# A change to a kernel

A Trainium2 kernel in raw Bass. Each change is traced through the code before it is run; then its result is given, and at the end why.

## The inputs

From the reference program:

~~~python
kernel_name = 'mk_adaln_ffn_d2_seqx_r4_7b3b1c'
~~~

The reference program's inputs, by name, type and shape:

~~~text
x: float32 [2, 1024, 256]
cond_64: float32 [2, 64]
mask_BxS_bf1: bool [2, 1024]
L0_cond_wt: float32 [8, 256]
L0_cond_wg: float32 [8, 64]
L0_cond_w_gate: float32 [8, 256, 128]
L0_cond_w_up: float32 [8, 256, 128]
L0_cond_w_down: float32 [8, 128, 256]
L0_cond_sw_gate: float32 [256, 256]
L0_cond_sw_up: float32 [256, 256]
L0_cond_sw_down: float32 [256, 256]
L0_ffn_router_w: float32 [8, 256]
L0_ffn_expert_gate: float32 [8, 256, 512]
L0_ffn_expert_up: float32 [8, 256, 512]
L0_ffn_expert_down: float32 [8, 512, 256]
L0_ffn_shared_gate: float32 [256, 512]
L0_ffn_shared_up: float32 [256, 512]
L0_ffn_shared_down: float32 [512, 256]
L1_cond_g_norm: float32 [256]
L1_cond_Wq: float32 [256, 1024]
L1_cond_Wkv: float32 [256, 128]
L1_cond_q_scale: float32 [64]
L1_cond_k_scale: float32 [64]
L1_cond_null_attn_bias: float32 [16]
L1_cond_w0: float32 [1, 256]
L1_cond_b0: float32 [256]
L1_cond_g0: float32 [256]
L1_cond_w1: float32 [256, 256]
L1_cond_b1: float32 [256]
L1_cond_g1: float32 [256]
L1_cond_w2: float32 [256, 16]
L1_cond_b2: float32 [16]
L1_cond_Wout: float32 [1024, 256]
L1_cond_g_out: float32 [256]
L1_ffn_Wr: float32 [256, 8]
L1_ffn_W1: float32 [8, 256, 1024]
L1_ffn_W2: float32 [8, 1024, 256]
~~~

## The kernel

This version passes the check below. Parts that the changes do not touch are left out, as marked.

~~~python
import numpy as np
import concourse.bass as bass
# ... lines 3 to 8 stand in the diff
U32 = mybir.dt.uint32
ALU = mybir.AluOpType
ACT = mybir.ActivationFunctionType
AX = mybir.AxisListType.X
P = 128
BATCH, SEQ, D = 2, 1024, 256
TOK = BATCH * SEQ
KT = D // P
NT = TOK // P
BLK = 512
NB = TOK // BLK
TPB = BLK // P
E = 8
HEADS, DH = 16, 64
NCH = HEADS * DH // P
NQ = SEQ // P
HG = 4
NHG = HEADS // HG
UNITS = NQ * NHG
# ... lines 28 to 31 left out
LROW = P - 1 + SEQ
PAR = {}
_at = 0
for _n, _w in (("w0", 2), ("b0", 2), ("g0", 2), ("b1", 2), ("g1", 2), ("gn", 2), ("go", 2), ("qs", 1),
               ("ks", 1), ("nk", 1), ("nab", 16), ("nv", 1), ("b2", 1)):
# ... lines 37 to 41 left out
MOE = [dict(mt=1, sh=2, pair=True, top=2), dict(mt=4, sh=4, pair=True, top=1),
       dict(mt=8, sh=0, pair=False, top=2)]
NBLK = [TOK * m["top"] // SB + E - 1 for m in MOE[:2]]
ETILES = (3, 2)
assert sum(ETILES) * P == CAP
SLOTS = [NBLK[0] * SB, NBLK[1] * SB, E * CAP]
NTAB = max(NBLK) + 1
# ... lines 49 to 55 stand in the diff
    blocks = NBLK[l] if l < 2 else E * len(ETILES)
    return NB * MOE[l]["sh"] + blocks * MOE[l]["mt"]
def build(nc, A):
    ctx = ExitStack()
    with ctx:
        def sb(name, shape, dt=F32):
            return ctx.enter_context(nc.sbuf_tensor(name, shape, dt))
        def sem(name):
            return ctx.enter_context(nc.semaphore(name))
        xT = sb("xT", [P, KT, TOK])
        cst = sb("cst", [P, C_END])
        par = sb("par", [P, PAR_END])
        wbuf = [sb(f"wbuf{i}", [P, 4096]) for i in range(2)]
        wsh = sb("wsh", [P, 3072])
# ... lines 70 to 82 stand in the diff
        bits = sb("bits", [P, BITS // 2 * STEP], I32)
        put_i = sb("put_i", [P, 2 * NT], U32)
        get_i = sb("get_i", [P, 2 * NT], U32)
        btab = sb("btab", [P, NTAB], I32)
        ps = ctx.enter_context(nc.psum_tensor("ps", [P, 8 * BLK], F32))
        def bank(i, n=BLK):
            return ps[:, i * BLK:i * BLK + n]
# ... lines 90 to 113 left out
        cmpb = sb("cmpb", [P, P], BF16)
        cmpc = sb("cmpc", [P, (STEP - 1) * P], BF16)
        stdc, rstd = [sm(928, 4), sm(1136, 4)], [sm(932, 4), sm(1140, 4)]
        qs8, knull, kn1, kn2 = sm(936, 1), sm(937, 2), sm(939, 1), sm(940, 1)
# ... lines 118 to 126 left out
        vsel = sm(1216, 2 * HEADS)
        pnull = sb("pnull", [P, BATCH * NQ * HEADS])
        yT = TA[:, 0:KT * TOK].rearrange("p (k t) -> p k t", k=KT)
        aT = TA[:, KT * TOK:2 * KT * TOK].rearrange("p (k t) -> p k t", k=KT)
# ... lines 131 to 137 left out
        zrow = PB[:, 6912:6912 + D]
        ablk = [TA[:, 12288:16384].rearrange("p (c t) -> p c t", c=NCH),
                PB[:, 4096:8192].rearrange("p (c t) -> p c t", c=NCH)]
# ... lines 141 to 145 left out
        lnb = [lout, wsh[:, 0:1024].rearrange("p (k t) -> p k t", k=KT)]
# ... lines 147 to 149 left out
        lrow = PB[0:HEADS, 5664:5664 + LROW]
        qraw = [wbuf[0][:, c * BLK:(c + 1) * BLK] for c in range(8)] + [wbuf[1][:, c * BLK:(c + 1) * BLK] for c in (0, 5, 6, 7)]
        qsq = [wbuf[1][:, (1 + i) * BLK:(2 + i) * BLK] for i in range(2)]
        qout = [wbuf[1][:, (3 + i) * BLK:(4 + i) * BLK] for i in range(2)]
        wqk = PB[:, 4096:4096 + KT * 9 * P].rearrange("p (k m) -> p k m", k=KT)
        wv = PB[:, 6400:6400 + KT * DH].rearrange("p (k m) -> p k m", k=KT)
        bsel = PB[0:18, 6528:6528 + 9 * P]
# ... lines 157 to 162 stand in the diff
        pnT = wsh[:, 768:1024]
# ... lines 164 to 170 stand in the diff
                for l in range(3)]
        ys_d = [nc.dram_tensor(f"slots_out{l}", (SLOTS[l], D), F32, kind="Internal").ap() for l in range(3)]
        p_d = nc.dram_tensor("null_prob", (HEADS, TOK), F32, kind="Internal").ap()
        pr_d = nc.dram_tensor("null_share", (HEADS, TOK), F32, kind="Internal").ap()
        r_d = nc.dram_tensor("attn_rden", (HEADS, TOK), F32, kind="Internal").ap()
        const_in = sem("const_in")
        relw_in = sem("relw_in")
        wsh_in = sem("wsh_in")
        ln_src, ln_mean, ln_xc, ln_sq = sem("ln_src"), sem("ln_mean"), sem("ln_xc"), sem("ln_sq")
        ln_var, ln_std, ln_rstd, ln_bc, ln_out = (sem("ln_var"), sem("ln_std"), sem("ln_rstd"), sem("ln_bc"),
                                                  sem("ln_out"))
        silu_done, w1_done, w2_done, rows_done, rows_out = (sem("silu_done"), sem("w1_done"), sem("w2_done"),
                                                            sem("rows_done"), sem("rows_out"))
        logits_done, top_diff, top_exp = sem("logits_done"), sem("top_diff"), sem("top_exp")
        ge_ready, ge_count = sem("ge_ready"), sem("ge_count")
        tie_ready, tie_count = sem("tie_ready"), sem("tie_count")
        rank_ready, rank_count = sem("rank_ready"), sem("rank_count")
        score_done, rows_in, zeroed = sem("score_done"), sem("rows_in"), sem("zeroed")
        M = []
        for l in range(3):
# ... lines 191 to 195 left out
            M.append({n: sem(f"m{l}_{n}") for n in names})
        got_in = [sem(f"got_in{i}") for i in range(RING)]
        GOT = [16 * (NT // RING) * sum(m["top"] for m in MOE[:l]) for l in range(3)]
        dchain, cap_chain, att_chain = sem("dve_chain"), sem("cap_chain"), sem("att_chain")
        q_sqfree, q_tr, q_rnT = sem("q_sqfree"), sem("q_tr"), sem("q_rnT")
        pool_init = sem("pool_init")
        qkv_w_in, wout_in = sem("qkv_w_in"), sem("wout_in")
        q_mm, q_copied, q_sq, q_n2, q_std, q_rn, q_rb, q_norm = (
            sem("q_mm"), sem("q_copied"), sem("q_sq"), sem("q_n2"), sem("q_std"), sem("q_rn"), sem("q_rb"),
            sem("q_norm"))
        q_out = [sem("q_out0"), sem("q_out1")]
        v_mm, v_done, lrev_done = sem("v_mm"), sem("v_done"), sem("lrev_done")
        nk_sq, nk_mm, nk_std, nk_done = sem("nk_sq"), sem("nk_mm"), sem("nk_std"), sem("nk_done")
# ... lines 209 to 223 stand in the diff
        LN_REL, LN_QKV, LN_PROJ = 0, 4, 8
        def lane(i):
            return i % 2 if i < LN_QKV else 0
        class Blocks:
            def __init__(self, l):
                if l < 2:
                    self.nw = (4, 2)[l]
                    self.blocks = [dict(nt=SB // P, w=i, row=i * SB, fresh=True) for i in range(self.nw)]
                    self.turns, self.rest = divmod(NBLK[l], self.nw)
# ... lines 233 to 241 left out
        def wslot(l, w):
            return wbuf[w // 2][:, w % 2 * 2048:(w % 2 + 1) * 2048] if l == 0 else wbuf[w]
# ... lines 244 to 248 left out
        for qt in range(NQ):
            EV.append(_e)
            _e += NHG * 2 * len(groups(qt))
        EV_B = _e
        TR_B = 2 * EV_B
        def tr_index(u, h, g):
            qt, hg = divmod(u, NHG)
            n = len(groups(qt))
            return 2 * EV[qt] + (hg * HG + h) * n + g
        TB = (4, 5, 2, 3, 0, 1)
        def tr_bank(u, h, g):
            return TB[(h * len(groups(u // NHG)) + g) % len(TB)]
        def ev_engine(u, h, g):
            return (h * len(groups(u // NHG)) + g) % 2
        def ev_index(u, h, g):
            qt, hg = divmod(u, NHG)
            n = len(groups(qt))
            return EV[qt] + hg * 2 * n + (h * n + g) // 2
# ... lines 267 to 269 left out
        def _(sp):
            def zero_slots(l):
                n = SLOTS[l] // P
                sp.dma_start(xs_d[l][0:SLOTS[l], :].rearrange("(p n) d -> p n d", n=n),
                             zrow.unsqueeze(1).broadcast_to((P, n, D))).then_inc(zeroed, 16)
# ... lines 275 to 283 left out
            def shared_weights(l):
                sp.dma_start(wsh[:, 0:wcols(MOE[l]["sh"], True)], A[f"wsh{l}"]).then_inc(wsh_in, 16)
            def blocks(l):
                m, bl, src, mt, ss = M[l], BL[l], A[f"wexp{l}"], MOE[l]["mt"], NB * MOE[l]["sh"]
                ncol = wcols(mt, MOE[l]["pair"])
                def weights(it, k):
                    w = k % bl.n if l < 2 else bl.blocks[k]["w"]
                    if l < 2:
                        ex = sp.value_load(btab[0:1, bass.ds(it * bl.n + k, 1)], min_val=0, max_val=E - 1)
                    else:
                        ex = it * 2 + w
                    sp.dma_start(wslot(l, w)[:, 0:ncol], src[bass.ds(ex, 1)].rearrange("a p n -> (a p) n"))\
                      .then_inc(m[f"w{w}"], 16)
                def load(it, k):
                    b = bl.blocks[k]
                    sp.dma_start(rin[k % 2][:, 0:b["nt"], :],
                                 xs_d[l][bass.ds(it * bl.rows_turn + b["row"], b["nt"] * P), :]
# ... lines 301 to 323 left out
                if l < 2:
                    for k in range(2, bl.n):
                        step(first, k, k)
                    with sp.Fori(1, bl.turns) as it:
# ... lines 328 to 331 left out
                else:
# ... lines 333 to 335 left out
                    with sp.Fori(1, bl.turns) as it:
# ... lines 337 to 348 left out
                sp.dma_start(dst, src).then_inc(qkv_w_in, 16)
            sp.wait_ge(M[1]["acc"], NB)
            for h in range(HEADS):
                sp.dma_start(TA[:, h * SEQ:(h + 1) * SEQ],
                             bass.AP(l_d.tensor, h * LROW, [[1, P], [1, SEQ]])).then_inc(toep_in, 16)
            for b in range(NB):
# ... lines 355 to 370 stand in the diff
                for u in range(UNITS):
                    qt, hg = divmod(u, NHG)
                    if hg == 0 and 1 <= qt < NQ - 1:
                        sp.wait_ge(sim_done, (b * UNITS + qt * NHG) * HG)
                        load_q(qt + 1)
                    sp.wait_ge(o_copied, b * UNITS + u + 1)
                    sp.dma_start(o_d[:, hg * 2:hg * 2 + 2, bass.ds(b * SEQ + qt * P, P)], obuf[u % 2][:, :, :])\
                      .then_inc(o_out[u % 2], 16)
                    sp.dma_start(d_d[hg * HG:(hg + 1) * HG, bass.ds(b * SEQ + qt * P, P)],
                                 dbuf[u % 2][DH:DH + 1, :].rearrange("a (h q) -> a h q", h=HG))\
                      .then_inc(o_out[u % 2], 16)
                for i in range(2):
                    sp.wait_ge(o_out[i], (b + 1) * (UNITS * 16))
# ... lines 384 to 386 left out
            def load_scale(b):
                for par_ in range(2):
                    for j in range(2):
                        sp.dma_start(rden[j][par_ * 64:par_ * 64 + 64, :, :],
                                     bass.AP(r_d.tensor, (par_ + 8 * j) * TOK + b * BLK,
                                             [[0, 64], [2 * TOK, 4], [1, BLK]])).then_inc(scale_in, 16)
            sp.dma_start(dcmp, d_d.rearrange("h (a t) -> (h a) t", a=8)).then_inc(den_in, 16)
            sp.wait_ge(pn_cp, 1)
# ... lines 395 to 410 stand in the diff
                    load_ab(b)
                if b:
                    sp.wait_ge(ab_scaled, b)
                load_scale(b)
            sp.wait_ge(proj_mm, NB)
            blocks(2)
# ... lines 417 to 420 left out
        def _(pe):
            mm = nc.tensor.matmul
            def mean_pe(i, src):
                pe.wait_ge(ln_src, i + 1)
                for k in range(KT):
                    last = mm(bank(3 * lane(i)), meanm, src[:, k, :], start=(k == 0), stop=(k == KT - 1))
                last.then_inc(ln_mean, 1)
            def var_pe(i):
                pe.wait_ge(ln_sq, i + 1)
                for t in range(TPB):
                    for k in range(KT):
                        last = mm(bank(3 * lane(i) + 1)[:, t:t + 1], sq[lane(i)][:, k, t * P:(t + 1) * P], meanm[:, 0:1],
                                  start=(k == 0), stop=(k == KT - 1))
                last.then_inc(ln_var, 1)
            def spread_pe(i):
                pe.wait_ge(ln_rstd, i + 1)
                for t in range(TPB):
                    last = mm(bank(3 * lane(i) + 2)[:, t * P:(t + 1) * P],
                              rstd[lane(i)][:, t:t + 1].broadcast_to((P, P)), ident, start=True, stop=True)
                last.then_inc(ln_bc, 1)
            def relpos_pe(r):
                n = r // 4
                for b in range(2):
# ... lines 444 to 450 left out
                    elif n == 0:
                        pe.wait_ge(silu_done, b + 1)
                        for mt_ in range(KT):
                            for k in range(KT):
                                last = mm(bank(3 * b + 2 * mt_), w1sb[:, k * D + mt_ * P:k * D + (mt_ + 1) * P],
                                          louts[b][:, k, :], start=(k == 0), stop=(k == KT - 1))
                        last.then_inc(w1_done, 1)
                    else:
                        pe.wait_ge(silu_done, 2 + b + 1)
                        for k in range(KT):
                            last = mm(bank(3 * b + 1)[0:HEADS, :], w2sb[:, k * HEADS:(k + 1) * HEADS], louts[b][:, k, :],
# ... lines 462 to 467 left out
            def logits_pe(l, src):
                for t in range(NT):
                    o = bank(7)[:, t * E:(t + 1) * E]
                    for k in range(KT):
                        last = mm(o, src[:, k, t * P:(t + 1) * P], wrt[:, (l * KT + k) * E:(l * KT + k + 1) * E],
                                  start=(k == 0), stop=(k == KT - 1 and l > 0))
                    if l == 0:
                        b = t * P // SEQ
                        last = mm(o, cond[0:64, b:b + 1].broadcast_to((64, P)), wg[0:64, :], start=False, stop=True)
                last.then_inc(logits_done, 1)
            def ranks_pe(l, n):
                for i in range(2):
                    pe.wait_ge(rank_ready, n * 2 + i + 1)
                    mm(bank(7)[:, 0:P], ones_bf[:, :] if i == 0 else tri_bf[:, :], cmpb[:, :], start=True, stop=True)\
# ... lines 482 to 522 left out
            def blocks_pe(l):
# ... lines 524 to 563 left out
                base = NB * MOE[l]["sh"]
# ... lines 565 to 590 left out
            mm(bank(5)[:, 0:1], b64, kn1, start=True, stop=True).then_inc(nk_mm, 1)
# ... lines 592 to 603 left out
            def n2_mm(b, c):
                pe.wait_ge(q_sq, b * 9 + c + 1)
                for t in range(TPB):
                    o = bank(5)[:, (t * 9 + c) * 2:(t * 9 + c) * 2 + 2]
                    last = mm(o, qsq[c % 2][:, t * P:(t + 1) * P], sel2, start=True, stop=True)
                last.then_inc(q_n2 if c == 8 else q_sqfree, 1)
            def spread_norm(b, c):
# ... lines 611 to 615 left out
                mm(bank(6 + n % 2), bsel[:, c * P:(c + 1) * P], rnT, start=True, stop=True).then_inc(q_rb, 1)
# ... lines 617 to 621 left out
            for b in range(NB):
                pe.wait_ge(ln_out, LN_QKV + b + 1)
                nxt = LN_QKV + b + 1
                for c in range(9):
# ... lines 626 to 631 left out
                    for k in range(KT):
                        last = mm(bank(3 + n % 2), wqk[:, k, c * P:(c + 1) * P], (lrev if c == 8 else lnb[b % 2])[:, k, :],
# ... lines 634 to 654 left out
                for t in range(TPB):
                    for k in range(KT):
                        last = mm(bank(1)[:, t * DH:(t + 1) * DH], lrev[:, k, t * P:(t + 1) * P], wv[:, k, :],
# ... lines 658 to 663 left out
            pe.wait_ge(nk_done, 2)
            with pe.Fori(0, BATCH) as b:
                ub = b * UNITS
                def left(u, banks):
                    last = {}
                    for h in range(HG):
                        for g in range(len(groups(u // NHG))):
                            if tr_bank(u, h, g) in banks:
                                last[ev_engine(u, h, g)] = ev_index(u, h, g) + 1
                    for e in sorted(last):
                        pe.wait_ge(evac[e], b * EV_B + last[e])
# ... lines 675 to 684 stand in the diff
                        if u * HG + h >= 2:
# ... lines 686 to 697 stand in the diff
                for u in range(UNITS):
                    qt, hg = divmod(u, NHG)
                    n = 0
                    done = []
                    for h in range(HG):
                        pe.wait_ge(exp_done, (ub + u) * HG + h + 1)
                        for g, (k0, k1) in enumerate(groups(qt)):
# ... lines 705 to 707 left out
                            if n == 2:
                                pe.wait_ge(added, (ub + u + 1) * HG)
# ... lines 710 to 715 left out
                    if u + 1 < UNITS:
                        sims(u + 1)
                    for e in range(2):
                        pe.wait_ge(evac[e], b * EV_B + EV[qt] + (hg + 1) * 2 * len(groups(qt)))
                    if u >= 1:
                        pe.wait_ge(o_copied, ub + u)
                    for kt in range(qt + 1):
                        last = mm(bank(6)[0:DH + 1, :], vcur[:, (NQ - 1 - qt + kt) * (DH + 1):(NQ - qt + kt) * (DH + 1)],
                           probT[:, kt, :, :].rearrange("p h q -> p (h q)"), start=(kt == 0), stop=(kt == qt))
                    last.then_inc(av_done, 1)
            pe.wait_ge(pn_done, BATCH * UNITS)
            for b in range(BATCH):
                last = nc.tensor.transpose(bank(0)[:, b * P:(b + 1) * P], pnull[:, b * P:(b + 1) * P], ident)
            last.then_inc(pn_tr, 1)
            pe.wait_ge(wout_in, 16)
            for c in range(NCH):
                last = mm(bank(1)[0:HEADS, 0:D], vsel[:, HEADS - 2 - 2 * c:2 * HEADS - 2 - 2 * c], wout[:, c, :],
                          start=(c == 0), stop=(c == NCH - 1))
# ... lines 734 to 740 stand in the diff
                for k in range(KT):
                    o = bank(3 + 2 * (b % 2) + k)
                    mm(o, wnull[:, k * P:(k + 1) * P], prT[:, b * BLK:(b + 1) * BLK], start=True, stop=False)
                    for c in range(NCH):
                        last = mm(o, wout[:, c, k * P:(k + 1) * P], ablk[b % 2][:, c, :],
                                  start=False, stop=(c == NCH - 1))
# ... lines 747 to 757 left out
            with pe.Fori(0, BITS // 2) as i:
                pe.wait_ge(ge_ready, i + 1)
                mm(bank(7)[:, 0:(STEP - 1) * P], ones_bf[:, :], cmpc[:, :], start=True, stop=True).then_inc(ge_count, 1)
            for i in range(3):
                pe.wait_ge(tie_ready, i + 1)
                mm(bank(7)[:, 0:P], ones_bf[:, :] if i < 2 else tri_bf[:, :], cmpb[:, :], start=True, stop=True)\
# ... lines 764 to 768 left out
        def _(act):
# ... lines 770 to 779 left out
            def rows_act(l):
# ... lines 781 to 783 left out
                for t in range(NT):
                    act.wait_ge(m["rowt"], t // 2 + 1)
                    src = ps[:, (4 + t // 2 % 2) * BLK + (t % 2) * D:(4 + t // 2 % 2) * BLK + (t % 2) * D + D]
# ... lines 787 to 791 left out
            def moe_act(l):
# ... lines 793 to 808 left out
                with act.Fori(0, bl.turns) as it:
# ... lines 810 to 861 left out
            with act.Fori(0, BATCH) as b:
                ub = b * UNITS
                def exps(u):
                    qt, hg = divmod(u, NHG)
                    for h in range(HG):
                        act.wait_ge(added, (ub + u) * HG + h + 1)
                        fn(prob[h][:, 0:(qt + 1) * P], prob[h][:, 0:(qt + 1) * P], ACT.Exp,
                           bias=negm[:, (u % 2) * 4 + h:(u % 2) * 4 + h + 1]).then_inc(exp_done, 1)
                    act.wait_ge(dn_done, ub + u + 1)
                    fn(pnull[:, bass.ds(b * (NQ * HEADS) + (qt * HEADS + hg * HG), HG)], dn, ACT.Exp).then_inc(pn_done, 1)
                exps(0)
                for u in range(UNITS):
                    qt, hg = divmod(u, NHG)
                    for h in range(HG):
# ... lines 876 to 881 left out
                    if u + 1 < UNITS:
                        exps(u + 1)
            act.wait_ge(pn_tr, 1)
            fn(pnT, bank(0)[:, 0:BATCH * P], ACT.Copy).then_inc(pn_cp, 1)
            act.wait_ge(wn_mm, 1)
            fn(wnull, bank(1)[0:HEADS, 0:D], ACT.Copy).then_inc(wn_cp, 1)
# ... lines 888 to 897 left out
        def _(pool):
# ... lines 899 to 902 left out
            def put_rows(l):
# ... lines 904 to 908 left out
                for t in range(NT):
                    if l:
                        pool.wait_ge(m["rows"], t + 1)
                    for c in range(MOE[l]["top"]):
                        nc.gpsimd.indirect_dma_start(
                            out=xs_d[l][:, :], out_offset=bass.IndirectOffsetOnAxis(ap=put_i[:, c * NT + t:c * NT + t + 1], axis=0),
                            in_=rows[:, t, :], in_offset=None).then_inc(m["put"], 16)
            def store_blocks(l):
                m, bl = M[l], BL[l]
                pool.sem_inc(m["yfree"], 2)
                def store(it, k):
                    b = bl.blocks[k]
                    pool.wait_ge(m["yrow"], it * bl.n + k + 1)
                    nc.gpsimd.dma_start(ys_d[l][bass.ds(it * bl.rows_turn + b["row"], b["nt"] * P), :]
# ... lines 923 to 926 left out
                with pool.Fori(0, bl.turns) as it:
# ... lines 928 to 931 left out
            def get_rows(l):
                m = M[l]
                for t in range(NT):
                    if t >= RING:
                        pool.wait_ge(m["mixt"], t - RING + 1)
                    for c in range(MOE[l]["top"]):
                        nc.gpsimd.indirect_dma_start(
                            out=got[t % RING][c], out_offset=None, in_=ys_d[l][:, :],
                            in_offset=bass.IndirectOffsetOnAxis(ap=get_i[:, c * NT + t:c * NT + t + 1], axis=0))\
                            .then_inc(got_in[t % RING], 16)
            for l in range(2):
                put_rows(l)
                store_blocks(l)
                get_rows(l)
            for b in range(NB):
                pool.wait_ge(ln_out, LN_QKV + b + 1)
# ... lines 948 to 953 stand in the diff
        @block.vector
        def _(dve):
            v = nc.vector
            chain = [0]
            def link(ins):
                chain[0] += 1
                ins.then_inc(dchain, 1)
                dve.wait_ge(dchain, chain[0])
            def center_dve(i, src):
# ... lines 963 to 965 left out
                v.tensor_tensor(xc[lane(i)], src, bank(3 * lane(i)).unsqueeze(1).broadcast_to((P, KT, BLK)), ALU.subtract)\
# ... lines 967 to 981 left out
            def relpos_dve(r):
                n = r // 4
                for b in range(2):
                    i = LN_REL + 2 * n + b
                    if r < 0:
                        for k in range(KT):
                            last = v.tensor_scalar(lsrcs[b][:, k, :], posr[:, b * BLK:(b + 1) * BLK], pr("w0", k), pr("b0", k),
                                                   ALU.mult, ALU.add)
# ... lines 990 to 996 left out
                    elif n == 0:
                        dve.wait_ge(w1_done, b + 1)
                        for k in range(KT):
                            last = v.tensor_scalar(lsrcs[b][:, k, :], bank(3 * b + 2 * k), pr("b1", k), None, ALU.add)
                        last.then_inc(ln_src, 1)
                    else:
                        dve.wait_ge(w2_done, b + 1)
                        v.tensor_scalar(lrow[:, P - 1 + b * BLK:P - 1 + (b + 1) * BLK], bank(3 * b + 1)[0:HEADS, :],
                                        par[0:HEADS, PAR["b2"][0]:PAR["b2"][1]], None, ALU.add).then_inc(rows_done, 1)
# ... lines 1006 to 1008 left out
            def bt(x):
                return x.unsqueeze(2).broadcast_to((P, NT, E))
            def be(x):
                return x.unsqueeze(1).broadcast_to((P, NT, E))
# ... lines 1013 to 1018 left out
            def second(first, tmp):
                link(v.scalar_tensor_tensor(out=tmp, in0=first, scalar=NEG, in1=L, op0=ALU.mult, op1=ALU.add))
            def route(l):
# ... lines 1022 to 1028 left out
                if l == 0:
                    v.tensor_tensor(Zc, M2, M1, ALU.subtract).then_inc(top_diff, 1)
# ... lines 1031 to 1041 left out
                else:
                    v.tensor_tensor(t3(R4), L3, bt(M1), ALU.subtract).then_inc(top_diff, 1)
# ... lines 1044 to 1098 left out
            def slots(l):
                if l == 1:
                    v.tensor_copy(cmpb[:, :], R1).then_inc(rank_ready, 1)
                elif l == 0:
                    v.tensor_tensor(cmpb[:, :], R1, R2, ALU.add).then_inc(rank_ready, 1)
# ... lines 1104 to 1143 left out
            def shared_dve(l, acc):
                m, sh = M[l], MOE[l]["sh"]
                def add(n):
# ... lines 1147 to 1151 left out
                    else:
                        v.tensor_tensor(a, a, y, ALU.add).then_inc(m["yacc"], 1)
# ... lines 1154 to 1172 left out
            def blocks_dve(l):
                m, bl, mt, pair = M[l], BL[l], MOE[l]["mt"], MOE[l]["pair"]
                def turn(it, n0, s0, nblk):
# ... lines 1176 to 1182 left out
                    def give_out(k):
# ... lines 1184 to 1186 left out
                        if bl.blocks[k]["nt"] == 3:
                            v.tensor_copy(yrow[o][:, 2, :], bank(2, D))
                        v.tensor_copy(yrow[o][:, 0:2, :], ps[:, 4 * BLK:6 * BLK]
                                      .rearrange("p (t d) -> p t d", t=2)[:, :, 0:D]).then_inc(m["yrow"], 1)
# ... lines 1191 to 1202 left out
                base = NB * MOE[l]["sh"]
                with dve.Fori(0, bl.turns) as it:
                    turn(it, it * bl.n, it * (bl.n * mt) + base, bl.n)
                if bl.rest:
                    turn(bl.turns, bl.turns * bl.n, bl.turns * bl.n * mt + base, bl.rest)
            def mix_dve(l, acc):
                m, top = M[l], MOE[l]["top"]
                def add(b):
                    dve.wait_ge(m["mixt"], (b + 1) * TPB)
                    a = acc[:, :, b * BLK:(b + 1) * BLK]
                    v.tensor_tensor(a, a, ps[:, mix_bank(l, b) * BLK:(mix_bank(l, b) + 2) * BLK]
                                    .rearrange("p (k t) -> p k t", k=KT), ALU.add).then_inc(m["acc"], 1)
                for t in range(NT):
# ... lines 1216 to 1219 left out
                    else:
                        link(v.tensor_scalar(g[0], g[0], wts[:, t:t + 1], None, ALU.mult))
                        v.scalar_tensor_tensor(out=g[0], in0=g[1], scalar=wts[:, NT + t:NT + t + 1], in1=g[0],
                                               op0=ALU.mult, op1=ALU.add).then_inc(m["mixed"], 1)
                    if t % TPB == (1 if l else 0) and t >= TPB:
                        add(t // TPB - 1)
                    if l == 0 and t and t % 2 == 0:
                        relpos_dve(t // 2 - 1)
                add(NB - 1)
# ... lines 1229 to 1239 left out
            v.tensor_tensor(kn1, pr("nk"), pr("nk"), ALU.mult).then_inc(nk_sq, 1)
# ... lines 1241 to 1245 left out
            link(v.tensor_tensor(kn2, kn2, pr("nk"), ALU.mult))
            link(v.tensor_tensor(kn2, kn2, pr("ks"), ALU.mult))
            v.tensor_scalar(knull, sel2, kn2, None, ALU.mult).then_inc(nk_done, 1)
            link(v.memset(vsel, 0.0))
            v.tensor_scalar(vsel[:, HEADS - 2:HEADS], sel2, pr("nv"), None, ALU.mult).then_inc(nk_done, 1)
# ... lines 1251 to 1255 left out
                dve.sem_inc(ln_src, 1)
            ln_dve(LN_QKV, xT[:, :, 0:BLK], lnb[0], "gn")
            def normalise(b, c):
                n = b * 9 + c
                dve.wait_ge(q_rb, n + 1)
                if c < NCH:
# ... lines 1262 to 1268 stand in the diff
                                       in1=bank(6 + n % 2), op0=ALU.mult, op1=ALU.mult).then_inc(q_norm, 1)
            for b in range(NB):
                nxt = LN_QKV + b + 1
                for c in range(9):
                    if b:
                        normalise(b - 1, c)
# ... lines 1275 to 1287 left out
                for t in range(TPB):
                    tt = (b ^ 1) * TPB + t
                    o = vall[:, tt * (DH + 1):(tt + 1) * (DH + 1)]
                    v.tensor_scalar(o[:, 0:DH], bank(1)[:, t * DH:(t + 1) * DH], maskf[:, tt:tt + 1], None, ALU.mult)
                    last = v.tensor_copy(o[:, DH:DH + 1], maskf[:, tt:tt + 1])
# ... lines 1293 to 1297 left out
            with dve.Fori(0, BATCH) as b:
                ub = b * UNITS
                at_c = [0]
                def tick(ins):
                    at_c[0] += 1
                    ins.then_inc(att_chain, 1)
                def adds(u):
                    qt, hg = divmod(u, NHG)
                    nk = (qt + 1) * P
                    o4 = (u % 2) * 4
                    sn = sn2[:, o4:o4 + 4]
                    dve.wait_ge(null_mm, ub + u + 1)
                    dve.wait_ge(sim_done, (ub + u) * HG + 1)
                    tick(v.tensor_tensor(sn, bank(7)[:, 0:HG], pr("nab")[:, hg * HG:(hg + 1) * HG], ALU.add))
                    for h in range(HG):
                        off = (hg * HG + h) * SEQ
                        tick(v.tensor_tensor_reduce(out=prob[h][:, 0:nk], in0=ps[:, (h % 2) * 2 * BLK:(h % 2) * 2 * BLK + nk],
                                                    in1=TA[:, off:off + nk], scale=1.0, scalar=-3.0e38,
                                                    op0=ALU.add, op1=ALU.max, accum_out=mx[:, o4 + h:o4 + h + 1]))
                        dve.wait_ge(att_chain, b * ATT_LINKS + at_c[0])
                        if h + 1 < HG:
                            dve.wait_ge(sim_done, (ub + u) * HG + h + 2)
                        v.tensor_scalar(negm[:, o4 + h:o4 + h + 1], mx[:, o4 + h:o4 + h + 1], sn[:, h:h + 1], -1.0,
                                        ALU.max, ALU.mult).then_inc(added, 1)
                    dve.wait_ge(added, (ub + u + 1) * HG)
# ... lines 1323 to 1329 stand in the diff
                    qt, hg = divmod(u, NHG)
                    for h in range(HG):
                        for g, (k0, k1) in enumerate(groups(qt)):
                            if ev_engine(u, h, g) != 1:
                                continue
                            dve.wait_ge(tr_done, b * TR_B + tr_index(u, h, g) + 1)
                            v.tensor_copy(probT[:, k0:k1, h, :], bank(tr_bank(u, h, g))[:, 0:(k1 - k0) * P]
                                          .rearrange("p (k q) -> p k q", q=P)).then_inc(evac[1], 1)
                    if u + 1 < UNITS:
                        adds(u + 1)
                    dve.wait_ge(av_done, ub + u + 1)
                    if u >= 2:
                        dve.wait_ge(o_out[u % 2], b * (UNITS * 16) + (u // 2) * 32)
# ... lines 1343 to 1345 left out
                    for a in range(2):
                        v.tensor_copy(obuf[u % 2][a * 64:a * 64 + 64, :, :], src[0:DH, :, a, :])
                    v.tensor_copy(dbuf[u % 2][DH:DH + 1, :], bank(6)[DH:DH + 1, :]).then_inc(o_copied, 1)
                assert at_c[0] == ATT_LINKS
            dve.wait_ge(den_in, 32)
            link(v.tensor_tensor(dcmp, dcmp, pcmp, ALU.add))
            link(v.reciprocal(rcmp, dcmp))
            v.tensor_tensor(pcmp, pcmp, rcmp, ALU.mult).then_inc(rden_done, 1)
# ... lines 1354 to 1371 left out
_OUT = ("out_dram", (P, KT, TOK))
def kernel(**inp):
# ... lines 1374 to 1383 left out
    def expert(gate, up, down):
        parts = [flat(feat(gate))] + ([flat(feat(up))] if up is not None else [])
        parts.append(flat(down.reshape(-1, P, D).transpose(1, 0, 2)))
# ... lines 1387 to 1389 left out
    def rep(a):
        return _np.broadcast_to(a.reshape(1, -1), (P, a.size))
# ... lines 1392 to 1394 left out
    arr["xT"] = c(feat(g["x"].reshape(TOK, D).T))
    cst = _np.zeros((P, C_END), _np.float32)
    cst[:, C_ID:C_ID + P] = _np.eye(P)
    cst[:, C_MEAN:C_MEAN + P] = 1.0 / D
# ... lines 1399 to 1413 left out
    pieces = dict(w0=col(g["L1_cond_w0"][0]), b0=col(g["L1_cond_b0"]), g0=col(g["L1_cond_g0"]),
                  b1=col(g["L1_cond_b1"]), g1=col(g["L1_cond_g1"]), gn=col(g["L1_cond_g_norm"]),
                  go=col(g["L1_cond_g_out"]), qs=dup(g["L1_cond_q_scale"]), ks=dup(g["L1_cond_k_scale"]),
                  nk=dup(cond[0]), nab=rep(g["L1_cond_null_attn_bias"]), nv=dup(cond[1]), b2=b2)
# ... lines 1418 to 1451 left out
~~~

## The check

Each version is built for the chip and then run in the instruction-level simulator with its race detector on. The run must end, and the outputs must be finite and agree with the reference within bounds. A version can fail by a data race, a semaphore race, a deadlock, NaN or inf, wrong values, a read of memory that it has not written, or a refusal by the build. The simulator fills memory that was never written with NaN and refuses most reads of bytes that still belong to an earlier tile.

## Change 1, to the kernel above

~~~diff
--- before.py
+++ after.py
@@ -3,6 +3,7 @@
 from concourse import mybir
 from contextlib import ExitStack
 F32 = mybir.dt.float32
+F32R = mybir.dt.float32r
 BF16 = mybir.dt.bfloat16
 I32 = mybir.dt.int32
 U8 = mybir.dt.uint8
@@ -49,7 +50,7 @@
 C_ID, C_MEAN, C_B64, C_TRI, C_SEL, C_WD, C_EPS = 0, 128, 256, 384, 512, 514, 522
 C_JT, C_KT, C_EB, C_TR = 523, 531, 531 + NTAB, 539 + NTAB
 C_END = C_TR + 2 * NT
-ATT_LINKS = UNITS * (HG + 1)
+ATT_LINKS = UNITS * (HG + 1) + 1
 def wcols(mt, pair):
     return (2 if pair else 1) * KT * mt * P + mt * D
 def steps_of(l):
@@ -70,13 +71,11 @@
         small = sb("small", [P, 2048])
         TA = sb("TA", [P, HEADS * SEQ])
         PB = sb("PB", [P, 8192])
-        kall = sb("kall", [P, TOK])
         vall = sb("vall", [P, NT * (DH + 1)])
-        kcur = sb("kcur", [P, SEQ])
+        kcur = [sb(f"kcur{i}", [P, SEQ], F32R) for i in range(2)]
         vcur = sb("vcur", [P, NQ * (DH + 1)])
-        qtile = [sb(f"qtile{i}", [P, NCH, P]) for i in range(2)]
+        qtile = [sb(f"qtile{i}", [P, HEADS, P], F32R) for i in range(2)]
         obuf = [sb(f"obuf{i}", [P, 2, P]) for i in range(2)]
-        dbuf = [sb(f"dbuf{i}", [DH + 1, HG * P]) for i in range(2)]
         ones_bf = sb("ones_bf", [P, P], BF16)
         tri_bf = sb("tri_bf", [P, P], BF16)
         mask8 = sb("mask8", [P, NT], U8)
@@ -157,6 +156,9 @@
         rnT = PB[0:18, 7680:7680 + BLK]
         prob = [PB[:, h * SEQ:(h + 1) * SEQ] for h in range(HG)]
         probT = PB[:, 4096:8192].rearrange("p (k h q) -> p k h q", k=NQ, h=HG)
+        qraw2 = [wbuf[1][:, i * 2048:(i + 1) * 2048].rearrange("p (h q) -> p h q", h=HEADS) for i in range(2)]
+        dbuf = [wsh[0:DH + 1, i * BLK:(i + 1) * BLK] for i in range(2)]
+        kall = wsh[:, 1024:3072]
         wout = wbuf[0][:, 0:NCH * D].rearrange("p (c m) -> p c m", c=NCH)
         rden = [wbuf[1][:, 0:2048].rearrange("p (c t) -> p c t", c=4), wbuf[1][:, 2048:4096].rearrange("p (c t) -> p c t", c=4)]
         dcmp, rcmp, pcmp = wsh[:, 0:256], wsh[:, 256:512], wsh[:, 512:768]
@@ -164,7 +166,7 @@
         wnull = wsh[0:HEADS, 1024:1024 + D]
         prT = TA[0:HEADS, 0:TOK]
         l_d = nc.dram_tensor("bias_rows", (HEADS, LROW), F32, kind="Internal").ap()
-        q_d = nc.dram_tensor("q_tiles", (P, NCH, TOK), F32, kind="Internal").ap()
+        q_d = nc.dram_tensor("q_tiles", (DH, HEADS, TOK), F32, kind="Internal").ap()
         o_d = nc.dram_tensor("attn_num", (P, NCH, TOK), F32, kind="Internal").ap()
         d_d = nc.dram_tensor("attn_den", (HEADS, TOK), F32, kind="Internal").ap()
         xs_d = [nc.dram_tensor(f"slots_in{l}", (SLOTS[l] + (2 * TOK if l == 2 else 0), D), F32, kind="Internal").ap()
@@ -209,15 +211,15 @@
         toep_in = sem("toep_in")
         kv_cur = sem("kv_cur")
         q_in = [sem("q_in0"), sem("q_in1")]
+        q_round, q_split = sem("q_round"), sem("q_split")
         null_mm, sim_done, added, dn_done = (sem("null_mm"), sem("sim_done"),
                                                         sem("added"), sem("dn_done"))
         exp_done, pn_done, tr_done = sem("exp_done"), sem("pn_done"), sem("tr_done")
         evac = [sem("evac_act"), sem("evac_dve")]
         av_done, o_copied = sem("av_done"), sem("o_copied")
         o_out, batch_stored = [sem("o_out0"), sem("o_out1")], sem("batch_stored")
-        pn_tr, pn_cp, pn_out, wn_mm, wn_cp, pr_in = (sem("pn_tr"), sem("pn_cp"), sem("pn_out"), sem("wn_mm"), sem("wn_cp"),
-                                                 sem("pr_in"))
-        den_in, rden_done, rden_out = sem("den_in"), sem("rden_done"), sem("rden_out")
+        pn_tr, pn_cp, den_out, wn_mm, wn_cp = sem("pn_tr"), sem("pn_cp"), sem("den_out"), sem("wn_mm"), sem("wn_cp")
+        den_in, rden_done = sem("den_in"), sem("rden_done")
         ab_in, scale_in = [sem("ab_in0"), sem("ab_in1")], sem("scale_in")
         ab_scaled, proj_mm, proj_cp = sem("ab_scaled"), sem("proj_mm"), sem("proj_cp")
         y_out = sem("y_out")
@@ -355,16 +357,19 @@
                 for c in range(NCH):
                     n = b * 9 + c
                     sp.wait_ge(q_norm, n + 1)
-                    sp.dma_start(q_d[:, c, b * BLK:(b + 1) * BLK], qout[c % 2]).then_inc(q_out[c % 2], 16)
+                    for a in range(2):
+                        sp.dma_start(q_d[:, 2 * c + a, b * BLK:(b + 1) * BLK], qout[c % 2][a * DH:(a + 1) * DH, :])\
+                          .then_inc(q_out[c % 2], 16)
             for i in range(2):
-                sp.wait_ge(q_out[i], 16 * NB * NCH // 2)
+                sp.wait_ge(q_out[i], 16 * NB * NCH)
             sp.wait_ge(q_norm, NB * 9)
             sp.dma_start(wout, A["wout"]).then_inc(wout_in, 16)
             sp.sem_inc(batch_stored, 1)
             with sp.Fori(0, BATCH) as b:
                 def load_q(qt):
-                    sp.dma_start(qtile[qt % 2][:, :, :], q_d[:, :, bass.ds(b * SEQ + qt * P, P)])\
-                      .then_inc(q_in[qt % 2], 16)
+                    for a in range(2):
+                        sp.dma_start(qraw2[qt % 2][a * DH:(a + 1) * DH, :, :], q_d[:, :, bass.ds(b * SEQ + qt * P, P)])\
+                          .then_inc(q_in[qt % 2], 16)
                 sp.wait_ge(kv_cur, b + 1)
                 load_q(0)
                 load_q(1)
@@ -395,16 +400,16 @@
             for b in range(BATCH):
                 for qt in range(NQ):
                     sp.dma_start(p_d[:, b * SEQ + qt * P:b * SEQ + (qt + 1) * P],
-                                 pnT[qt * HEADS:(qt + 1) * HEADS, b * P:(b + 1) * P]).then_inc(pn_out, 16)
-            sp.wait_ge(pn_out, 16 * BATCH * NQ)
+                                 pnT[qt * HEADS:(qt + 1) * HEADS, b * P:(b + 1) * P]).then_inc(den_out, 16)
+            sp.wait_ge(den_out, 16 * BATCH * NQ)
             sp.dma_start(pcmp, p_d.rearrange("h (a t) -> (h a) t", a=8)).then_inc(den_in, 16)
             load_ab(0)
             load_ab(1)
             sp.wait_ge(rden_done, 1)
-            sp.dma_start(r_d.rearrange("h (a t) -> (h a) t", a=8), rcmp).then_inc(rden_out, 16)
-            sp.dma_start(pr_d.rearrange("h (a t) -> (h a) t", a=8), pcmp).then_inc(rden_out, 16)
-            sp.wait_ge(rden_out, 32)
-            sp.dma_start(prT, pr_d).then_inc(pr_in, 16)
+            sp.dma_start(r_d.rearrange("h (a t) -> (h a) t", a=8), rcmp).then_inc(den_out, 16)
+            sp.dma_start(pr_d.rearrange("h (a t) -> (h a) t", a=8), pcmp).then_inc(den_out, 16)
+            sp.wait_ge(den_out, 16 * (BATCH * NQ + 2))
+            sp.dma_start(prT, pr_d).then_inc(den_in, 16)
             for b in range(NB):
                 if b >= 2:
                     sp.wait_ge(proj_mm, b - 1)
@@ -675,10 +680,9 @@
                 def sims(u):
                     qt, hg = divmod(u, NHG)
                     nk = (qt + 1) * P
-                    if hg == 0:
-                        pe.wait_ge(q_in[qt % 2], (b * (NQ // 2) + qt // 2 + 1) * 16)
-                    for c in range(2):
-                        last = mm(bank(7)[:, 2 * c:2 * c + 2], qtile[qt % 2][:, hg * 2 + c, :], knull,
+                    pe.wait_ge(q_split, ub + u + 1)
+                    for h in range(HG):
+                        last = mm(bank(7)[:, h:h + 1], qraw2[qt % 2][0:DH, hg * HG + h, :], knull[0:DH, 0:1],
                                   start=True, stop=True)
                     last.then_inc(null_mm, 1)
                     for h in range(HG):
@@ -686,12 +690,12 @@
                             pe.wait_ge(added, (ub + u) * HG + h - 1)
                         if h < 2 and u:
                             left(u - 1, (2 * h, 2 * h + 1))
-                        base = (h % 2) * 64
                         for f in range(0, nk, BLK):
                             w = min(BLK, nk - f)
-                            last = mm(ps[:, (h % 2) * 2 * BLK + f:(h % 2) * 2 * BLK + f + w],
-                                      qtile[qt % 2][base:base + 64, hg * 2 + h // 2, :], kcur[base:base + 64, SEQ - nk + f:SEQ - nk + f + w],
-                                      start=True, stop=True)
+                            for i in range(2):
+                                last = mm(ps[:, (h % 2) * 2 * BLK + f:(h % 2) * 2 * BLK + f + w],
+                                          qtile[qt % 2][:, hg * HG + h, :], kcur[i][:, SEQ - nk + f:SEQ - nk + f + w],
+                                          start=(i == 0), stop=(i == 1))
                         last.then_inc(sim_done, 1)
                 pe.wait_ge(kv_cur, b + 1)
                 sims(0)
@@ -734,7 +738,7 @@
             last.then_inc(wn_mm, 1)
             pe.wait_ge(pn_cp, 1)
             pe.wait_ge(wn_cp, 1)
-            pe.wait_ge(pr_in, 16)
+            pe.wait_ge(den_in, 48)
             for b in range(NB):
                 pe.wait_ge(ab_scaled, b + 1)
                 prev = LN_PROJ + b - 1
@@ -948,6 +952,25 @@
                 if b:
                     pool.wait_ge(v_mm, b)
                 nc.gpsimd.tensor_copy(lrev, lnb[b % 2][:, :, ::-1]).then_inc(lrev_done, 1)
+            pool.wait_ge(nk_done, 2)
+            zeros = vsel[:, 0:1].unsqueeze(2).broadcast_to((P, HG, P))
+            with pool.Fori(0, BATCH) as b:
+                pool.wait_ge(kv_cur, b + 1)
+                for u in range(UNITS):
+                    qt, hg = divmod(u, NHG)
+                    heads = slice(hg * HG, (hg + 1) * HG)
+                    if hg == 0:
+                        pool.wait_ge(q_in[qt % 2], (b * (NQ // 2) + qt // 2 + 1) * 32)
+                        if qt >= 2:
+                            pool.wait_ge(sim_done, (b * UNITS + (qt - 1) * NHG) * HG)
+                    raw = qraw2[qt % 2][:, heads, :]
+                    if u:
+                        pool.wait_ge(q_split, b * UNITS + u)
+                    nc.gpsimd.tensor_tensor(qtile[qt % 2][:, heads, :], raw, zeros, ALU.add).then_inc(q_round, 1)
+                    pool.wait_ge(q_round, b * UNITS + u + 1)
+                    lo = qtile[qt % 2][DH:P, heads, :]
+                    nc.gpsimd.tensor_tensor(lo, qraw2[qt % 2][DH:P, heads, :], lo.bitcast(F32), ALU.subtract)\
+                        .then_inc(q_split, 1)
             put_rows(2)
             store_blocks(2)
             get_rows(2)
@@ -1262,7 +1285,7 @@
                     dst = qout[c % 2]
                     w = b * (NCH // 2) + c // 2
                     if w:
-                        dve.wait_ge(q_out[c % 2], 16 * w)
+                        dve.wait_ge(q_out[c % 2], 32 * w)
                 else:
                     dst = kall[:, (b ^ 1) * BLK:((b ^ 1) + 1) * BLK]
                 v.scalar_tensor_tensor(out=dst, in0=qraw[n % len(qraw)], scalar=(qs8 if c < NCH else pr("ks")),
@@ -1323,7 +1346,10 @@
                     if u:
                         dve.wait_ge(pn_done, ub + u)
                     v.tensor_tensor(dn, sn, negm[:, o4:o4 + 4], ALU.add).then_inc(dn_done, 1)
-                v.tensor_copy(kcur[:, :], kall[:, bass.ds(b * SEQ, SEQ)])
+                keys = kall[:, bass.ds(b * SEQ, SEQ)]
+                tick(v.tensor_copy(kcur[0][:, :], keys))
+                dve.wait_ge(att_chain, b * ATT_LINKS + 1)
+                v.tensor_tensor(kcur[1][:, :], keys, kcur[0][:, :].bitcast(F32), ALU.subtract)
                 v.tensor_copy(vcur[:, :], vall[:, bass.ds(b * (NQ * (DH + 1)), NQ * (DH + 1))]).then_inc(kv_cur, 1)
                 adds(0)
                 for u in range(UNITS):
~~~

### Trace

1. The diff in order.
- `F32R` is added. `ATT_LINKS` gains 1.
- `kall` and `dbuf` lose their own allocations. `kcur` becomes two F32R tiles and `qtile` becomes `[P, HEADS, P]` F32R.
- New views: `qraw2` on `wbuf[1]`, `dbuf` on `wsh[0:65, 0:1024]`, `kall` on `wsh[:, 1024:3072]`.
- `q_d` becomes (64, 16, TOK).
- Semaphores `q_round` and `q_split` are new. `pn_out`/`rden_out` fold into `den_out`, and `pr_in` folds into `den_in`.
- SP: two stores per `qout`, and two loads per q tile into `qraw2`.
- PE: null logits read `qraw2`, and sims are two accumulating matmuls over K=128.
- Pool: a new loop rounds and splits q. DVE: the `q_out` wait doubles and `kcur` is split.

2. Space. Per partition, `kall` gives back 8192 B and `dbuf` 2×2048 B. `kcur` adds 4096 B and `qtile` adds 2×4096 B. The net is 0.

3. `ATT_LINKS`. Each `adds` ticks 1+HG=5 times, 32 units give 160, and the new `tick(v.tensor_copy(kcur[0]...` makes 161. UNITS*5+1 = 161. In batch 1 the wait is 161+1 for the first tick, and later waits use `at_c` 2 to 161. The assert holds. The DVE read of `kcur[0]` by the subtract comes behind `dve.wait_ge(att_chain, b * ATT_LINKS + 1)`, as the Trainium skill's vector page demands for a same-engine read after write.

4. Arithmetic. Rows 0–63 of `qtile` hold the rounded q, and rows 64–127 are overwritten with q minus rounded q. `kcur[0]` and `kcur[1]` hold k rounded and the remainder on both halves; the removed code read keys at both base 0 and base 64, so both halves carry k. The sum over 128 rows and both `i` is (hi+lo)(k0+k1). Flags `start=(i == 0), stop=(i == 1)` are adjacent in one bank, with no other group between. The null logit uses `knull[0:DH, 0:1]`, which is `sel2` column 0 times `kn2`, so each head gets its own column of bank 7.

5. Does `zeros` hold zeros? `vsel` is memset and only columns HEADS-2 and HEADS-1 are then written. Column 0 stays 0, and Pool waits `nk_done` 2. All Pool operands are in SBUF, so the no-PSUM rule holds.

6. Semaphores of the q path. One tile load is 2 DMAs, 32 counts, on `q_in[qt%2]`. Pool waits (b*4 + qt//2 + 1)*32: 32 for b=0 qt=0, 128 for qt=6, 256 for b=1 qt=7. Within one slot, load qt+2 is issued only after `sim_done` for tile qt, which PE reaches after `q_split`, so only one tile's load per slot is in flight. `q_round` and `q_split` each advance once per unit, and Pool waits for each before the next instruction.

7. Reuse of `qraw2` and `qtile`. At qt=1 SP waits sim_done 16, so tile 0's null matmuls, sims and the Pool reads before them are done; then tile 2 is loaded into slot 0. Pool at qt=2 waits the same 16 before rewriting `qtile[0]`. Across batches `kv_cur` b+1 follows DVE's last `av_done`, which follows all sims. `qraw2` shares `wbuf[1]` with `qsq` and `qout`; SP first waits both `q_out` at 16*4*8=512 and `q_norm` 36. 4 blocks × 4 chunks × 32 = 512 agrees, and so does `32 * w`.

8. Merged counters. `den_out`: 16 stores give 256, then two more give 288 = 16*(16+2). `den_in`: DVE waits 32, and the third load follows `rden_done`, which DVE raises after that wait. PE waits 48. No early filling is possible.

9. `kall` in `wsh`. It spans columns 1024 to 3071. Layer 1's shared weights take wcols(4, True) = 2048+1024 = 3072 columns, but PE has passed them before the QKV matmuls that `q_rb` depends on. `lnb[1]` is columns 0–1023 and disjoint. `wnull` at 1024–1279 is written after `wn_mm`, long after the last copy out of `kall`.

10. `dbuf` in `wsh`. `dbuf[1]` is `wsh[0:65, 512:1024]`; the row used is partition 64. Tenants of these columns: the shared weights and `lnb[1]` before, `dcmp`/`rcmp`/`pcmp` at 0–767 and `pnT = wsh[:, 768:1024]` after. `dcmp` and the rest are loaded by SP after both `o_out` waits, so those follow the last `dbuf` stores. `pnT` is written by ScalarE, not SP.

11. What orders `fn(pnT, bank(0)[:, 0:BATCH * P], ACT.Copy)` after the last use of `dbuf[1]`? Unit 31 of batch 1 is odd, so DVE runs `v.tensor_copy(dbuf[u % 2][DH:DH + 1, :], bank(6)...).then_inc(o_copied, 1)` into partition 64, columns 512–1023, after `av_done` 64. SP then waits o_copied 64 and reads that row by DMA. On the other side ACT waits only `pn_tr` 1. PE issues the transposes right after the unit loop, behind `pe.wait_ge(pn_done, BATCH * UNITS)`. `pn_done` 64 is raised in ACT's `exps(31)`, before unit 31's own AV product.

12. Could another wait close it? PE's `o_copied` wait in unit 31 is `ub + u` = 63, the preceding unit. No wait on o_copied 64 stands between the last `av_done` and the transposes. ACT's lines 876–881 are not printed, but they evacuate `probT`, which the AV product of the same unit needs; a wait there on o_copied 64 could never be met. The loops are per engine, with no printed join. So after the AV matmul, two chains run independently: DVE copy into `dbuf[1]` then DMA store; and PE transposes then ACT write of `pnT`. They share partition 64, columns 768–1023. The Trainium skill's overview says the engines run in parallel and synchronise only through semaphores. The ACT write is unordered with both the DVE write and the DMA read.

13. Consequence in value: the denominators of heads 14 and 15 for the last query tile could be overwritten, or `pnT` row 64 could be. Whichever happens, the pair is unordered on every schedule.

14. Weighing. The q split, key split, counters and space all hold by the printed lines. The overlay of `dbuf[1]` on `pnT` removed a separation that had needed no wait and added no wait in its place. The forecast is a data race reported on `wsh`, ahead of any wrong value.

Verdict before the run: it fails with a data race (chance of passing: 4 in 100).

### Result

The version failed with a data race.

~~~text
RaceCondition: Single-core race (core 0)
WRITE(wsh) without proper synchronization with prior op READ(wsh) that updates o_out1 to 992, but this WRITE only waited on o_out1 >= 960. The prior op is SDMA packets on HWDGE queue of SP (qSPDynamicHW) engines 0,1,2,3 (#333 on engine 0).
Prior Instruction I-939 :  SP DMACopy out=[dt.float32@attn_den_set:R[SP_tmp_937][[2048, 4], [1, 1], [1, 128]], R64[SP_bcreg1_lo:SP_bcreg1_hi]] in=[dt.float32@wsh_set+197120:[[3072, 1], [128, 4], [1, 128]], R64[SP_bcreg1_lo:SP_bcreg1_hi]] queue=qSPDynamicHW mode=Copy oob_is_err=True cce_op=AluOpType.bypass single_packet=False ant_dge_precooked=False  update:S[o_out1]+=16
Current Instruction I-7126 : ACT Activation wait:S[pn_tr]>=1 out=[dt.float32@wsh_set+768:[[3072, 128], [1, 256]]] in=[dt.float32@ps_set:[[4096, 128], [1, 256]], 0, 1, 0] func=ActivationFunctionType.Copy  update:S[pn_cp]++1
~~~

## Trying a fix

Steps 11 and 12 found it: the prior op stores `dbuf[1]` from `wsh`, the current op writes `pnT`. The 992 is the `d_d` store of unit 29 in batch 1. ScalarE needs `o_out1` at 1024, which also covers unit 31's copy and store.

~~~diff
--- before.py
+++ after.py
@@ -887,4 +887,5 @@
                         exps(u + 1)
             act.wait_ge(pn_tr, 1)
+            act.wait_ge(o_out[1], BATCH * UNITS * 16)
             fn(pnT, bank(0)[:, 0:BATCH * P], ACT.Copy).then_inc(pn_cp, 1)
             act.wait_ge(wn_mm, 1)
~~~

Each batch adds 16 * 32 = 512 to `o_out[1]`, so 1024 is its final count and comes only after every odd store. Those stores follow `o_copied` and need nothing from `pn_cp`, so no cycle arises. `dbuf[0]` ends at column 511, below `pnT`. The remaining risk is a later fault that the race hid, in the values of the split or the overlays on `wsh`. Chance of passing: 87 in 100.

The patched version passed the check.

The run confirms that waiting for 1024 on `o_out1` removes the race and that the check finds no other fault behind it; it was not made on a chip. The patch cures the fault. It gives up the overlap of ScalarE's `pnT` copy with the odd units' last stores, the `obuf` stores included because they share that semaphore. PE's transposes may still run beside them, and the whole change stays.

## Why change 1 failed

A compute write to shared columns has to be ordered after the last DMA read of them, and for a DMA issued by SP a chain that waits neither for that DMA's own increment nor for a later DMA's on its queue gives no such order. Before `pnT` is written, the chain back from `pn_tr` runs through PE's `pe.wait_ge(o_copied, ub + u)`, value 63. That covers DVE only up to unit 30, hence unit 29's own wait, 512 + 14*32 = 960. DVE's wait in unit 31 follows `av_done` 64, which the transposes do not await. Before the change `dbuf` had its own allocation.

A chip is exposed too: the Trainium skill's overview says engines synchronise only through semaphores, and `pnT` can overwrite a denominator row not yet stored (not run).

The trace in hindsight. The trace's forecast was right, and steps 11 and 12 decided it. Step 11 follows unit 31; the message names unit 29's store, which the same missing wait leaves open. The DVE write of unit 31 against the same ACT write is unreported; the wait for 1024 orders it too, because SP stores that row only after `o_copied` 64.

Step 3 is false in "later waits use `at_c` 2 to 161": the second tick has no wait, so they start at 3. Step 6 is false in "Pool waits for each before the next instruction": unit 0 skips the `q_split` wait under `if u:`, and in batch 1 `kv_cur` orders it instead. Step 10 is false in "`dcmp` and the rest are loaded by SP": `rcmp` is written by DVE's `v.reciprocal(rcmp, dcmp)`, which `den_in` orders after SP's waits. Step 12 rested on unprinted ScalarE lines, though its argument from `av_done` covers them. The patched version, which keeps the q split, key split and merged counters, shows that those parts hold in the simulator.

To carry over. When a buffer loses its own allocation and becomes a view on a shared one, list every earlier and later view of the same columns, and for each writer find the order that covers the last accesses through the view before it, DMA reads included, not just the last compute on another engine.
